# A change to a kernel

A Trainium2 kernel in raw Bass. Each change is traced through the code before it is run; then its result is given, and at the end why.

## The inputs

The reference program's inputs, by name, type and shape:

~~~text
x: float32 [4, 512, 512]
ctx_1024: float32 [4, 512, 256]
L0_attn_weight_qkv: float32 [768, 512]
L0_attn_weight_proj: float32 [512, 512]
L0_xattn_in_proj_w: float32 [512, 256]
L0_xattn_conv_w: float32 [512, 4]
L0_xattn_conv_b: float32 [512]
L0_xattn_x_proj_w: float32 [48, 512]
L0_xattn_dt_proj_w: float32 [512, 16]
L0_xattn_dt_proj_b: float32 [512]
L0_xattn_A_log: float32 [512, 16]
L0_xattn_D: float32 [512]
L0_ffn_lut: float32 [16]
L0_ffn_gate_idx: int32 [1376, 512]
L0_ffn_up_idx: int32 [1376, 512]
L0_ffn_down_idx: int32 [512, 1376]
~~~

## The kernel

This version passes the check below. Parts that the changes do not touch are left out, as marked.

~~~python
import concourse.bass as bass
from concourse import mybir
from contextlib import ExitStack
S, L, H = 4, 512, 512
QT, HD = 4, 32
DM, DI, DS, DR, TAPS = 256, 512, 16, 16, 4
P = 128
LQ = L // S
ET = DI // P
HT = H // P
CR = 4
DR_RING = 8
SR = 3
GR = 4
NB = 4
F = 1376
FT = -(-F // P)
FLAST = F - (FT - 1) * P
EPS = 1e-5
MASKED = -1e30
def decoder_kernel(nc, xT, x, ctxT, wqkvT, wpT, ipT, chan, xpT, dtT, lut, idx, ident_c, headsum_c, spread_c,
                   pick_c, out):
    f32, bf16, i32 = mybir.dt.float32, mybir.dt.bfloat16, mybir.dt.int32
    ALU, ACT, AX = mybir.AluOpType, mybir.ActivationFunctionType, mybir.AxisListType
    x1_scratch = nc.dram_tensor("x1_scratch", [S, L, H], f32, kind="Internal").ap()
    y_scratch = nc.dram_tensor("y_scratch", [S, DI, L], f32, kind="Internal").ap()
    y2_scratch = nc.dram_tensor("y2_scratch", [S, DI, L], f32, kind="Internal").ap()
    c_scratch = nc.dram_tensor("c_scratch", [S, DS, L], f32, kind="Internal").ap()
    x2_scratch = nc.dram_tensor("x2_scratch", [S, L, H], f32, kind="Internal").ap()
    wd_scratch = nc.dram_tensor("wd_scratch", [FT, P, H], f32, kind="Internal").ap()
    top = ExitStack()
    with top:
        def sem(name, ctx=top):
            return ctx.enter_context(nc.semaphore(name))
        ident = top.enter_context(nc.sbuf_tensor("ident", [P, P], f32))
        banks = top.enter_context(nc.psum_tensor("banks", [P, 8, 512], f32))
        stats = top.enter_context(nc.sbuf_tensor("stats", [P, 4, 6], f32))
        meanvar = top.enter_context(nc.sbuf_tensor("meanvar", [P, 4, 2], f32))
        vareps = top.enter_context(nc.sbuf_tensor("vareps", [P, 4], f32))
        rstd = top.enter_context(nc.sbuf_tensor("rstd", [P, 4], f32))
        shift = top.enter_context(nc.sbuf_tensor("shift", [P, 4], f32))
        minus_half = top.enter_context(nc.sbuf_tensor("minus_half", [P, 4], f32))
        layer(nc, top, ident, banks, (stats, meanvar, vareps, rstd, shift, minus_half), xT, x, ctxT, wqkvT, wpT,
              ipT, chan, xpT, dtT, ident_c, x1_scratch, y_scratch, y2_scratch, c_scratch, lut, idx, x2_scratch,
              wd_scratch, out)
def layer(nc, top, ident, banks, ln, xT, x, ctxT, wqkvT, wpT, ipT, chan, xpT, dtT, ident_c, x1_scratch,
          y_scratch, y2_scratch, c_scratch, lut, idx, x2_scratch, wd_scratch, out):
    f32, f32r, i32 = mybir.dt.float32, mybir.dt.float32r, mybir.dt.int32
    ALU, ACT, AX = mybir.AluOpType, mybir.ActivationFunctionType, mybir.AxisListType
    stats, meanvar, vareps, rstd, shift, minus_half = ln
    def sem(name):
        return top.enter_context(nc.semaphore(name))
    NH = 4 * QT
    scan_buffers, row_buffers, ffn_buffers = ExitStack(), ExitStack(), ExitStack()
    with scan_buffers as ctx:
        def sb(name, shape, dt=f32):
            return ctx.enter_context(nc.sbuf_tensor(name, shape, dt))
        wqkv = sb("wqkv", [P, HT, 6 * P])
        wp = sb("wp", [P, QT, H])
        ip = sb("ip", [P, DM // P, DI])
        ch = sb("ch", [P, ET, TAPS + 3 + DS])
        xp_w = sb("xp_w", [P, ET, 3 * DS])
        dt_w = sb("dt_w", [4 * DS, DI])
        ctx_sb = sb("ctx_sb", [P, DM // P, L])
        xT_sb = sb("xT_sb", [P, HT, S, LQ])
        x_sb = sb("x_sb", [P, S, H])
        kv = sb("kv", [P, S, 2 * P])
        prod_a = sb("prod_a", [P, 4, H])
        prod_b = sb("prod_b", [P, 3, H])
        score = sb("score", [P, S, S, NH])
        prob = sb("prob", [P, S, S, NH])
        rowmax = sb("rowmax", [P, S, NH])
        rowsum = sb("rowsum", [P, S, NH])
        rowinv = sb("rowinv", [P, S, NH])
        attT = sb("attT", [P, S, QT, LQ])
        u = sb("u", [P, ET, L])
        delta0, duT0 = sb("delta0", [P, ET, L]), sb("duT0", [P, S, DI])
        bc_dt = sb("bc_dt", [4 * DS, L])
        sb("conv_at", [P, 72])
        conv_in = sb("conv_in", [P, ET, L])
        negA = sb("negA", [P, ET, DS])
        BT = sb("BT", [P, 2, S, DS])
        delta1, duT1 = sb("delta1", [P, ET, L]), sb("duT1", [P, S, DI])
        delta, duT = (delta0, delta1), (duT0, duT1)
        scaled = sb("scaled", [P, SR, S, DI])
        crep = sb("crep", [P, CR, L])
        decay = sb("decay", [P, DR_RING, L])
        state = sb("state", [P, GR, ET, L])
    ROW = HT * L
    with row_buffers as ctx:
        ctx.enter_context(nc.sbuf_tensor("gates_at", [P, 40], f32))
        gate_in = ctx.enter_context(nc.sbuf_tensor("gate_in", [P, 2, ROW], f32))
        rows_in = ctx.enter_context(nc.sbuf_tensor("rows_in", [P, S - 1, 2 * ROW], f32))
    with ffn_buffers as ctx:
        def sb(name, shape, dt=f32):
            return ctx.enter_context(nc.sbuf_tensor(name, shape, dt))
        table = sb("table", [P, 16])
        table_gap = sb("table_gap", [P, 8])
        wait_here = sb("wait_here", [P, 7])
        pool_wait_here = sb("pool_wait_here", [P, 2])
        x2T = sb("x2T", [P, S, 2, HT, L], f32r)
        idx_sb = sb("idx_sb", [P, 3, H], i32)
        bit0 = sb("bit0", [P, 2, H], i32)
        bits = sb("bits", [P, 3, H], i32)
        leaf = sb("leaf", [P, 4, H])
        w32 = sb("w32", [P, 3, H])
        wgu = sb("wgu", [P, 2, 2, 2, H], f32r)
        hT = sb("hT", [P, FT, S * L])
        silu = sb("silu", [P, 2, 512])
        b_rows, c_rows, dt_ones = bc_dt[0:DS, :], bc_dt[DS:2 * DS, :], bc_dt[2 * DS:3 * DS + 1, :]
        log_term = conv_in
        x_last = conv_in
        x_at = lambda c: x_sb if c < S - 1 else x_last
        conv_w = lambda et, j: ch[:, et, j:j + 1]
        conv_b = lambda et: ch[:, et, TAPS:TAPS + 1]
        skip_d = lambda et: ch[:, et, TAPS + 2:TAPS + 3]
        a_log = ch[:, :, TAPS + 3:TAPS + 3 + DS]
        (ip_in, ch_in, ident_in, wqkv_in, wp_in, w_in, ctx_in, xT_in, x_in, negA_ready, setup_done, mask_ready, half_ready,
         inproj_out, xp_ready, tap_ready, u_ready, xproj_out, bc_ready, bt_out, bt_ready, dt_out, abs_ready, expneg_ready, log_ready,
         rounded_ready, rest_ready, base_ready, delta_ready, uT_out,
         uT_ready, deltaT_out, duT_ready, scaled_ready, decay_ready, dbu_out, scan_ready, hc_ready, skip_ready, y_init,
         odd_first, kv_out, kv_ready, q_out, prod_ready, score_ready, max_ready, sub_ready, exp_ready, sum_ready,
         inv_ready, prob_ready, pv_step, att_out, attT_ready, proj_out, res_ready, stat_ready, mv_ready, ve_ready,
         rstd_ready, mean_rstd_ready, shift_ready, x1_ready, c_stored, x1_out, y_out, ysum_out) = [sem(n) for n in (
             "ip_in ch_in ident_in wqkv_in wp_in w_in ctx_in xT_in x_in negA_ready setup_done mask_ready half_ready "
             "inproj_out xp_ready tap_ready u_ready xproj_out bc_ready bt_out bt_ready dt_out abs_ready expneg_ready log_ready rounded_ready rest_ready base_ready delta_ready uT_out "
             "uT_ready deltaT_out duT_ready scaled_ready decay_ready dbu_out scan_ready hc_ready skip_ready y_init "
             "odd_first kv_out kv_ready q_out prod_ready score_ready max_ready sub_ready exp_ready sum_ready "
             "inv_ready prob_ready pv_step att_out attT_ready proj_out res_ready stat_ready mv_ready ve_ready "
             "rstd_ready mean_rstd_ready shift_ready x1_ready c_stored x1_out y_out ysum_out").split()]
        added = [sem(f"added{r}") for r in range(GR)]
        crep_in = [sem(f"crep_in{r}") for r in range(CR)]
        UN = DS * ET
        UNITS = S * UN
        G0 = DS * S - DS // 2
        N_W = 3
        DOWN = (3, 2, 1)
        N_ROW = len(DOWN)
        nth = lambda s: S - 1 - s
        PV = [(i, j) for i in DOWN for j in range(i + 1)]
        N_PV = len(PV)
        pv_done = lambda i: sum(k + 1 for k in DOWN if k >= i)
        DT_JOBS = lambda m: [(kind, m, e + d) for e in (0, 2) for kind in ("dt", "expneg") for d in (0, 1)]
        RAMP_JOBS = ([("in", 0, et) for et in range(ET)] + [("kv", 0, 0), ("xp", 0, 0), ("kv", 0, 1), ("kv", 0, 2)] + DT_JOBS(0)
                     + [("bt", 0, 0), ("kv", 0, 3)] + [("uT", 0, lc) for lc in range(S)] + [("q", 0, 3)]
                     + [("dT", 0, lc) for lc in range(S)] + [("q", 0, 2), ("q", 0, 1)])
        NEXT_AT = {(0, 0): ("in", 0), (0, 1): ("in", 1), (0, 2): ("in", 2), (0, 3): ("in", 3),
                   (4, 2): ("kv", 0), (4, 3): ("kv", 1), (6, 0): ("kv", 2), (6, 1): ("kv", 3),
                   (7, 1): ("uT", 2), (7, 2): ("uT", 3), (8, 0): ("dt", 0), (8, 1): ("dt", 1),
                   (10, 0): ("dt", 2), (10, 1): ("dt", 3), (12, 0): ("q", 3), (12, 1): ("q", 2), (12, 2): ("q", 1),
                   (12, 3): ("dT", 0), (13, 0): ("dT", 1), (13, 1): ("dT", 2), (13, 2): ("dT", 3)}
        ALSO_AT = {(4, 1): ("xp", 0), (6, 1): ("bt", 0), (7, 0): ("uT", 0)}
        THEN_AT = {(7, 0): ("uT", 1)}
        ATT_ORDER = (3, 0, 2, 1)
        ATT_AT = {(3, 0): 3, (3, 1): 0, (4, 1): 2, (6, 0): 1}
        LAST_ATT_AT = {(3, 0): 3, (3, 1): 0, (4, 0): 2, (5, 0): 1}
        att_nth = ATT_ORDER.index
        PROJ_AT = {(14, 1): 3, (14, 2): 2, (14, 3): 1, (15, 0): 0}
        LAST_PROJ_AT = {(5, 1): 3, (5, 3): 2, (6, 1): 1, (6, 3): 0}
        def jobs_of(b, n, et):
            out = []
            att_at = ATT_AT if b + 1 < S else LAST_ATT_AT
            if (n, et) in att_at:
                out.append(("att", b, att_at[n, et]))
            if b + 1 < S:
                for table in (ALSO_AT, NEXT_AT, THEN_AT):
                    if (n, et) in table:
                        kind, i = table[n, et]
                        out.append((kind, b + 1, i))
                        if kind == "dt" and i % 2:
                            out += [("expneg", b + 1, i - 1), ("expneg", b + 1, i)]
            proj_at = PROJ_AT if b + 1 < S else LAST_PROJ_AT
            if (n, et) in proj_at:
                out.append(("proj", b, proj_at[n, et]))
            return out
        ORDERED = RAMP_JOBS + [job for b in range(S) for n in range(DS) for et in range(ET) for job in jobs_of(b, n, et)]
        N_RAMP = len(RAMP_JOBS)
        BANK = [at % 8 if at < N_RAMP else NB + at % (8 - NB) for at in range(len(ORDERED))]
        bank_of = lambda job: BANK[ORDERED.index(job)]
        def group_sum(g):
            if g >= G0:
                return ysum_out, ET * (g - G0) + ET
            if g % DS == 1:
                return odd_first, 16 * (g // DS) + 16
            return added[g % GR], 16 * sum(i % DS != 1 for i in range(g % GR, g + 1, GR))
        y_rows = y_scratch.rearrange("b (p t) l -> p b (t l)", p=P)
        y2_rows = y2_scratch.rearrange("b (p t) l -> p b (t l)", p=P)
        group = lambda g: state[:, g % GR].rearrange("p t l -> p (t l)")
        def freed(job):
            kind, m, i = job
            return {"in": (tap_ready, (TAPS - 1) * (ET * m + i + 1)),
                    "kv": (kv_ready, S * m + i + 1), "q": (prod_ready, N_ROW * m + nth(i) + 1),
                    "xp": (bc_ready, m + 1), "bt": (bt_ready, m + 1), "dt": (base_ready, ET * m + i + 1),
                    "expneg": (delta_ready, ET * m + i + 1), "uT": (uT_ready, S * m + i + 1),
                    "dT": (duT_ready, S * m + i + 1), "att": (attT_ready, S * m + att_nth(i) + 1),
                    "proj": (res_ready, S * m + nth(i) + 1)}[kind]
        def bank_freed(job):
            at = ORDERED.index(job)
            before = [ORDERED[i] for i in range(at) if BANK[i] == BANK[at]]
            return freed(before[-1]) if before else ()
        def ramp_freed(bank):
            return freed([ORDERED[i] for i in range(N_RAMP) if BANK[i] == bank][-1])
        flat_x2T = x2T[:].rearrange("p b s t n -> p (b s t n)")
        flat_h = hT[:].rearrange("p f n -> p (f n)")
        taken = [rows_in[:, b, :] for b in range(S - 1)] + [flat_h[:, 0:2 * ROW]]
        yb = [t[:, 0:ROW].rearrange("p (t l) -> p t l", l=L) for t in taken]
        x1b = [t[:, ROW:2 * ROW].rearrange("p (t h) -> p t h", h=H) for t in taken]
        gate = [gate_in[:, 0, :], gate_in[:, 1, :], gate_in[:, 0, :], flat_h[:, 2 * ROW:3 * ROW]]
        gate = [t.rearrange("p (t h) -> p t h", h=H) for t in gate]
        GATED = {0: 1, 3: 5, 1: 6, 2: 7}
        def x1_tile(b, lt):
            return x1b[b][:, lt, :] if lt < 3 else x_last[:, b, :]
        WD, HG, HTILE = FT * H, 512, FT * P
        wd = [flat_x2T[:, s * WD:(s + 1) * WD].rearrange("p (f n) -> p f n", n=H) for s in range(2)]
        hg = [[flat_x2T[:, 2 * WD + (2 * r + s) * HG:2 * WD + (2 * r + s + 1) * HG] for s in range(2)]
              for r in range(2)]
        flat_wgu = wgu[:].rearrange("p a b c n -> p (a b c n)")
        at_lo = 2 * WD + 4 * HG
        h_hi = [flat_wgu[:, r * HTILE:(r + 1) * HTILE].rearrange("p (f n) -> p f n", n=P) for r in range(2)]
        h_lo = [flat_x2T[:, at_lo + r * HTILE:at_lo + (r + 1) * HTILE].rearrange("p (f n) -> p f n", n=P)
                for r in range(2)]
        res = leaf
        x2_out = [sem(f"x2_out{b}") for b in range(S)]
        x1_in = [sem(f"x1_in{b}") for b in range(S)]
        y_in = [sem(f"y_in{b}") for b in range(S)]
        idx_in = [sem(f"idx_in{c}") for c in range(3)]
        wd_in = [sem(f"wd_in{r}") for r in range(3)]
        (gate_ready, gated, sum_out, stat2_ready, mv2_ready, ve2_ready, rstd2_ready,
         shift2_ready, x2_ready, x2T_out, x2hi_ready, x2lo_ready, lut_in, gap_ready, bits_ready,
         top_ready, leaf_ready, leaf7_ready, mux_ready, whi_ready, wlo_ready, wd_stored, gate_up_out, silu_ready,
         h_ready, wdhi_ready, wdlo_ready, hghi_ready, hglo_ready, group_step, hhi_ready, hlo_ready, down_out, x2_in,
         res4_ready, stat4_ready, mv4_ready, ve4_ready, rstd4_ready, shift4_ready, out_ready, stored) = [
             sem(n) for n in (
                 "gate_ready gated sum_out stat2_ready mv2_ready ve2_ready rstd2_ready "
                 "shift2_ready x2_ready x2T_out x2hi_ready x2lo_ready lut_in gap_ready bits_ready "
                 "top_ready leaf_ready leaf7_ready mux_ready whi_ready wlo_ready wd_stored gate_up_out silu_ready "
                 "h_ready wdhi_ready wdlo_ready hghi_ready hglo_ready group_step hhi_ready hlo_ready down_out x2_in "
                 "res4_ready stat4_ready mv4_ready ve4_ready rstd4_ready shift4_ready out_ready stored").split()]
        TT = S * L // P
        GT = 4
        TB = S * L // 512
        RR = 4
        LEAF_ROLE = [0, 1, 2, 3, 1, 3, 2, 4]
        MUX = [(0, 1, 1), (2, 3, 1), (0, 2, 2), (1, 3, 1), (2, 4, 1), (1, 2, 2), (0, 1, 3)]
        MUX_LEAVES = [2, 4, 4, 6, 7, 7, 7]
        MUX_AFTER = {2: 2, 5: 5, 6: 6}
        LEAF_AFTER = {4: 1, 5: 2, 6: 3}
        LEAF_AFTER_LAST = {1: 5, 2: 4, 3: 6}
        ROLES = [(None, 0, 1, 3, 2), (None, 2, 3, 1, 0)]
        def buffer(role, c, parity):
            return leaf[:, ROLES[parity][role], :] if role else w32[:, c, :]
        HALVES = [(b, (2 * h, 2 * h + 1)) for b in range(S) for h in range(2)]
        def half_bank(k, i):
            return 2 * (k % 4) + i
        ORDER = [("split", 4), ("split", 5), ("norm", 0), ("norm", 1), ("split", 6), ("norm", 2), ("norm", 3),
                 ("norm", 4)]
        for t in range(7, TT):
            ORDER += [("split", t), ("norm", t - 2)]
        ORDER += [("norm", TT - 2), ("norm", TT - 1)]
        with nc.Block() as block:
            @block.sync
            def _(sp):
                def load_ctx(m):
                    if m:
                        sp.wait_ge(inproj_out, ET * m)
                    sp.dma_start(ctx_sb[:], ctxT.rearrange("(t p) (b l) -> p t b l", p=P, b=S)[:, :, m, :])\
                        .then_inc(ctx_in, 16)
                def load_xT(c):
                    if c:
                        sp.wait_ge(q_out, N_ROW * c)
                        sp.wait_ge(kv_out, S * c)
                    for t in range(HT):
                        source = xT.rearrange("(t p) (s c l) -> t p s c l", p=P, s=S, c=S)[t, :, :, c, :]
                        sp.dma_start(xT_sb[:, t], source).then_inc(xT_in, 16)
                def load_x(c):
                    if c == S - 1:
                        sp.wait_ge(delta_ready, ET * S)
                        sp.wait_ge(x_in, 16 * c)
                    elif c:
                        sp.wait_ge(x1_out, 16 * c)
                    sp.dma_start(x_at(c)[:], x.rearrange("s (c p) h -> p s c h", p=P)[:, :, c, :]).then_inc(x_in, 16)
                def store_c(m):
                    sp.wait_ge(bc_ready, m + 1)
                    sp.dma_start(c_scratch[m], c_rows).then_inc(c_stored, 16)
                def repeat_c(g):
                    m, n = divmod(g, DS)
                    if n == 0:
                        sp.wait_ge(c_stored, 16 * (m + 1))
                    if g >= CR:
                        sp.wait_ge(hc_ready, ET * (g - CR) + ET)
                    sp.dma_start(crep[:, g % CR, :], c_scratch[m, n:n + 1, :].to_broadcast([P, L]))\
                        .then_inc(crep_in[g % CR], 16)
                def store_x1(c):
                    sp.wait_ge(x1_ready, S * c + S)
                    sp.dma_start(x1_scratch.rearrange("s (c p) h -> p s c h", p=P)[:, :, c, :], x_sb[:])\
                        .then_inc(x1_out, 16)
                def store_skip(m):
                    sp.wait_ge(skip_ready, ET * m + ET)
                    sp.dma_start(y_rows[:, m], u[:].rearrange("p t l -> p (t l)")).then_inc(y_init, 16)
                def store_first_odd(m):
                    sp.wait_ge(hc_ready, UN * m + 2 * ET)
                    sp.dma_start(y2_rows[:, m], group(DS * m + 1)).then_inc(odd_first, 16)
                def load_idx(f, c):
                    sp.dma_start(idx_sb[:, c, :], idx[f, :, c * H:(c + 1) * H]).then_inc(idx_in[c], 16)
                def next_idx(f, c):
                    sp.wait_ge(mux_ready, f * 21 + 7 * c + 7)
                    load_idx(f + 1, c)
                def store_x2(b):
                    sp.wait_ge(x2_ready, b * 4 + 4)
                    sp.dma_start(x2_scratch[b].rearrange("(t p) h -> p t h", p=P), x1b[b]).then_inc(x2_out[b], 16)
                def store_wd(f):
                    sp.wait_ge(mux_ready, f * 21 + 21)
                    sp.dma_start(wd_scratch[f], w32[:, 2, :]).then_inc(wd_stored, 16)
                def load_row(b):
                    sp.wait_ge(y_out, 16 * b + 16)
                    sp.dma_start(x1b[b][:, 0:3, :], x1_scratch[b].rearrange("(t p) h -> p t h", p=P)[:, 0:3, :])\
                        .then_inc(x1_in[b], 16)
                    sp.dma_start(yb[b], y_scratch[b].rearrange("(p t) l -> p t l", p=P)).then_inc(y_in[b], 16)
# ... lines 319 to 398 left out
            def _(pe):
                mm = nc.tensor.matmul
                def in_proj(m, et, bank):
                    if et == 0:
                        pe.wait_ge(ctx_in, 16 * m + 16)
                    for t in range(DM // P):
                        last = mm(banks[:, bank, :], ip[:, t, et * P:(et + 1) * P], ctx_sb[:, t, :],
                                  start=t == 0, stop=t == DM // P - 1)
                    last.then_inc(inproj_out, 1)
# ... lines 408 to 415 left out
                def project_q(c, s, bank):
                    for t in range(HT):
                        last = mm(banks[:, bank, :], xT_sb[:, t, s, :], wqkv[:, t, 0:QT * P],
                                  start=t == 0, stop=t == HT - 1)
                    last.then_inc(q_out, 1)
                def x_proj(m, bank):
                    pe.wait_ge(w_in, 16 * N_W)
                    pe.wait_ge(u_ready, ET * m + ET)
                    for et in range(ET):
                        last = mm(banks[0:3 * DS, bank, :], xp_w[:, et, :], u[:, et, :],
                                  start=et == 0, stop=et == ET - 1)
                    last.then_inc(xproj_out, 1)
                def b_transposed(m, bank):
                    pe.wait_ge(bc_ready, m + 1)
                    for lc in range(S):
                        last = nc.tensor.transpose(banks[:, bank, lc * DS:(lc + 1) * DS],
                                                   b_rows[:, lc * LQ:(lc + 1) * LQ], ident[0:DS, 0:DS])
                    last.then_inc(bt_out, 1)
                def delta_mm(m, et, bank):
                    pe.wait_ge(bc_ready, m + 1)
                    mm(banks[:, bank, :], dt_w[2 * DS:3 * DS + 1, et * P:(et + 1) * P], dt_ones, start=True, stop=True)\
                        .then_inc(dt_out, 1)
                def u_transposed(m, lc, bank):
                    pe.wait_ge(u_ready, ET * m + ET)
                    for et in range(ET):
                        last = nc.tensor.transpose(banks[:, bank, et * P:(et + 1) * P],
                                                   u[:, et, lc * LQ:(lc + 1) * LQ], ident[:])
                    last.then_inc(uT_out, 1)
                def delta_transposed(m, lc, bank):
                    pe.wait_ge(delta_ready, ET * m + ET)
                    for et in range(ET):
                        last = nc.tensor.transpose(banks[:, bank, et * P:(et + 1) * P],
                                                   delta[m % 2][:, et, lc * LQ:(lc + 1) * LQ], ident[:])
                    last.then_inc(deltaT_out, 1)
# ... lines 450 to 462 left out
                def project(c, s, bank):
                    if s == S - 1 and c == 0:
                        pe.wait_ge(wp_in, 16)
                    pe.wait_ge(attT_ready, S * c + att_nth(s) + 1)
                    for t in range(QT):
                        last = mm(banks[:, bank, :], attT[:, s, t if s else 0, :], wp[:, t, :], start=t == 0, stop=t == QT - 1)
                    last.then_inc(proj_out, 1)
                def do_job(job):
# ... lines 471 to 484 left out
                    elif kind == "bt":
                        b_transposed(m, bank)
                    elif kind == "dt":
                        delta_mm(m, i, bank)
                    elif kind == "uT":
# ... lines 490 to 505 left out
                def state_summed(g, et):
                    if g == G0 and et == 0:
                        pe.wait_ge(res_ready, S * S)
                        pe.wait_ge(attT_ready, S * S)
                    pe.wait_ge(hc_ready, ET * g + et + 1)
                    mm(banks[:, NB + et, :], ident[:], state[:, g % GR, et, :], start=g == G0, stop=False)\
                        .then_inc(ysum_out, 1)
                def rest_summed():
                    pe.wait_ge(y_in[S - 1], 16)
                    for et in range(ET):
                        mm(banks[:, NB + et, :], ident[:], yb[S - 1][:, et, :], start=False, stop=True)\
                            .then_inc(ysum_out, 1)
# ... lines 518 to 585 left out
                def down(bank, f, hi, lo):
                    rows = P if f < FT - 1 else FLAST
                    for n, (h, w) in enumerate(((hi, wd[0]), (hi, wd[1]), (lo, wd[0]))):
                        last = mm(banks[:, bank, :], h[0:rows], w[0:rows, f, :],
                                  start=f == 0 and n == 0, stop=f == FT - 1 and n == 2)
                    return last
# ... lines 592 to 613 left out
            def _(act):
                A = nc.scalar.activation
# ... lines 616 to 623 left out
                def keep_in(m, et):
                    if et == 0 and m:
                        act.wait_ge(u_ready, ET * m)
                        act.wait_ge(delta_ready, ET * m)
                    act.wait_ge(inproj_out, ET * m + et + 1)
                    A(conv_in[:, et, :], banks[:, bank_of(("in", m, et)), :], ACT.Identity, bias=conv_b(et),
                      scale=conv_w(et, TAPS - 1)).then_inc(xp_ready, 1)
                def silu_u(m):
                    if m:
                        act.wait_ge(y_init, 16 * m)
                    for et in range(ET):
                        act.wait_ge(tap_ready, (TAPS - 1) * (ET * m + et + 1))
                        A(u[:, et, :], conv_in[:, et, :], ACT.Silu).then_inc(u_ready, 1)
                    nc.scalar.preload_act_table_set("natural_log_exp_and_others")
                def keep_kv(c, s):
                    if s == 0 and c:
                        act.wait_ge(pv_step, N_PV * c)
                        act.wait_ge(att_out, S * (c - 1) + att_nth(0) + 1)
                    act.wait_ge(kv_out, S * c + s + 1)
                    A(kv[:, s, :], banks[:, bank_of(("kv", c, s)), 0:2 * P], ACT.Copy).then_inc(kv_ready, 1)
# ... lines 644 to 652 left out
                def keep_bt(m):
                    act.wait_ge(bt_out, m + 1)
                    A(BT[:, m % 2].rearrange("p c n -> p (c n)"), banks[:, bank_of(("bt", m, 0)), 0:S * DS], ACT.Copy)\
                        .then_inc(bt_ready, 1)
                def softplus_parts(m, pair):
                    for et in pair:
                        act.wait_ge(dt_out, ET * m + et + 1)
                        if et == 0:
                            act.wait_ge(u_ready, ET * m + ET)
                        A(log_term[:, et, :], banks[:, bank_of(("dt", m, et)), :], ACT.Abs).then_inc(abs_ready, 1)
                    for et in pair:
                        act.wait_ge(abs_ready, ET * m + et + 1)
# ... lines 665 to 672 left out
                def keep_uT(m):
                    if m >= 2:
                        act.wait_ge(scaled_ready, S * DS * (m - 1))
                    for lc in range(S):
                        act.wait_ge(uT_out, S * m + lc + 1)
                        A(duT[m % 2][:, lc, :], banks[:, bank_of(("uT", m, lc)), :], ACT.Copy).then_inc(uT_ready, 1)
                def skip_term(m):
                    act.wait_ge(xproj_out, m + 1)
                    act.wait_ge(uT_out, S * m + S)
                    for et in range(ET):
                        A(u[:, et, :], u[:, et, :], ACT.Copy, scale=skip_d(et)).then_inc(skip_ready, 1)
                def exp_scores(c):
                    act.wait_ge(sub_ready, c + 1)
                    A(prob[:], prob[:], ACT.Exp, scale=float(HD) ** -0.5).then_inc(exp_ready, 1)
# ... lines 687 to 695 left out
                def normalized(c):
                    act.wait_ge(shift_ready, c + 1)
                    for s in range(S):
                        A(x_at(c)[:, s, :], x_at(c)[:, s, :], ACT.Identity, bias=shift[:, s:s + 1], scale=rstd[:, s:s + 1])\
                            .then_inc(x1_ready, 1)
# ... lines 701 to 790 left out
                def norm_apply(k):
                    b, lts = HALVES[k]
                    act.wait_ge(shift2_ready, k + 1)
                    for i, lt in enumerate(lts):
                        A(x1b[b][:, lt, :], banks[:, half_bank(k, i), :], ACT.Identity, bias=shift[:, lt:lt + 1],
                          scale=rstd[:, lt:lt + 1]).then_inc(x2_ready, 1)
# ... lines 797 to 807 left out
                def leaves(f, c, par, js=range(7), first=False):
                    n7 = f * 21 + 7 * c
                    parity = (par + c) % 2
                    act.wait_ge(bits_ready, f * 9 + 3 * c + 1)
                    for j in js:
                        if j == 0:
# ... lines 814 to 820 left out
                        elif not (first and c == 0):
                            act.wait_ge(mux_ready, n7 - 7 + LEAF_AFTER_LAST[j])
                        A(buffer(LEAF_ROLE[j], c, parity), bit0[:, parity, :], ACT.Identity,
                          bias=table[:, 2 * j:2 * j + 1], scale=table_gap[:, j:j + 1]).then_inc(leaf_ready, 1)
                        if j == 3 and c:
# ... lines 826 to 829 left out
                def silus(f, tb):
                    act.wait_ge(gate_up_out, f * 4 + tb + 1)
                    if not isinstance(f, int) or f or tb >= 2:
                        act.wait_ge(h_ready, f * 4 + tb - 1)
                    A(silu[:, tb % 2, :], banks[:, 2 * tb, :], ACT.Silu).then_inc(silu_ready, 1)
                early, late = range(4), range(4, 7)
                gates(0)
                gates(1)
                gates(3)
                gates(2)
                act.wait_ge(gap_ready, 1)
                leaves(0, 0, 0, early, first=True)
                norm_apply(0)
                leaves(0, 0, 0, late, first=True)
                norm_apply(1)
                x2T_hi(0)
                leaves(0, 1, 0, early, first=True)
                norm_apply(2)
                x2T_hi(1)
                leaves(0, 1, 0, late, first=True)
                norm_apply(3)
                x2T_hi(2)
                leaves(0, 2, 0, early, first=True)
                norm_apply(4)
                x2T_hi(3)
                norm_apply(5)
                x2T_hi(4)
                leaves(0, 2, 0, late, first=True)
                norm_apply(6)
                x2T_hi(5)
                norm_apply(7)
                x2T_hi(6)
                x2T_hi(7)
                leaves(1, 0, 1)
                silus(0, 0)
                silus(0, 1)
                leaves(1, 1, 1)
                silus(0, 2)
                leaves(1, 2, 1)
                silus(0, 3)
                def tile(f, par):
                    for c in range(3):
                        leaves(f + 1, c, par)
                        silus(f, c)
                    silus(f, 3)
                with act.Fori(1, FT - 2, 2) as f:
                    tile(f, 0)
                    tile(f + 1, 1)
                tile(FT - 2, 0)
                for tb in range(TB):
                    silus(FT - 1, tb)
                act.wait_ge(h_ready, FT * 4)
                act.wait_ge(gate_up_out, FT * 4)
                for f in range(FT):
                    act.wait_ge(wd_in[f % 3], 16 * (f // 3 + 1))
                    A(wd[0][:, f, :], w32[:, f % 3, :], ACT.Copy).then_inc(wdhi_ready, 1)
                    if f >= 2:
                        act.wait_ge(group_step, f - 1)
                    A(hg[f % 2][0], hT[:, f, 0:GT * P], ACT.Copy).then_inc(hghi_ready, 1)
                for what, t in ORDER:
                    if what == "split":
                        if t >= GT + 2:
                            act.wait_ge(down_out, t - 1)
                        A(h_hi[t % 2], hT[:, :, t * P:(t + 1) * P], ACT.Copy).then_inc(hhi_ready, 1)
                    else:
                        act.wait_ge(shift4_ready, t + 1)
                        A(res[:, t % RR, :], res[:, t % RR, :], ACT.Identity, bias=shift[:, t % 4:t % 4 + 1],
                          scale=rstd[:, t % 4:t % 4 + 1]).then_inc(out_ready, 1)
            @block.vector
            def _(dve):
                V = nc.vector
                def earlier_taps(m, et):
                    dve.wait_ge(xp_ready, ET * m + et + 1)
                    for back in range(1, TAPS):
                        if back > 1:
                            dve.wait_ge(tap_ready, (TAPS - 1) * (ET * m + et) + back - 1)
                        V.scalar_tensor_tensor(conv_in[:, et, back:], banks[:, bank_of(("in", m, et)), 0:L - back],
                                               conv_w(et, TAPS - 1 - back), conv_in[:, et, back:], ALU.mult, ALU.add)\
                            .then_inc(tap_ready, 1)
                def head_products(c, i):
                    buf = prod_a if i in (3, 1) else prod_b
                    if i == S - 1:
                        dve.wait_ge(kv_ready, S * c + S)
                        if c:
                            dve.wait_ge(att_out, S * c)
                    if i < 2:
                        dve.wait_ge(score_ready, N_ROW * c + nth(i + 2) + 1)
                    dve.wait_ge(q_out, N_ROW * c + nth(i) + 1)
                    shape = [P, i + 1, QT, P]
                    V.tensor_tensor(buf[:, 0:i + 1, :].rearrange("p j (t d) -> p j t d", d=P),
                                    banks[:, bank_of(("q", c, i)), :].rearrange("p (t d) -> p t d", d=P).unsqueeze(1)
                                    .to_broadcast(shape),
                                    kv[:, 0:i + 1, 0:P].unsqueeze(2).to_broadcast(shape), ALU.mult)\
                        .then_inc(prod_ready, 1)
                def head_sums(c, i):
                    buf = prod_a if i in (3, 1) else prod_b
                    dve.wait_ge(prod_ready, N_ROW * c + nth(i) + 1)
                    if i == S - 1 and c:
                        dve.wait_ge(sub_ready, c)
                    V.tensor_reduce(score[:, i, 0:i + 1, :], buf[:, 0:i + 1, :].rearrange("p j (h d) -> p j h d", d=HD),
                                    AX.X, ALU.add).then_inc(score_ready, 1)
                def row_maximum(c):
                    dve.wait_ge(score_ready, N_ROW * c + N_ROW)
                    V.tensor_reduce(rowmax[:], score[:].rearrange("p i j h -> p i h j"), AX.X, ALU.max)\
                        .then_inc(max_ready, 1)
                def row_inverse(c):
                    dve.wait_ge(exp_ready, c + 1)
                    V.tensor_reduce(rowsum[:], prob[:].rearrange("p i j h -> p i h j"), AX.X, ALU.add)\
                        .then_inc(sum_ready, 1)
                    dve.wait_ge(sum_ready, c + 1)
                    V.reciprocal(rowinv[:], rowsum[:]).then_inc(inv_ready, 1)
                def softplus(m, pair):
                    x = lambda et: banks[:, bank_of(("dt", m, et)), :]
                    t = lambda et: banks[:, bank_of(("expneg", m, et)), :]
                    full = lambda et: delta[m % 2][:, et, :]
                    for et in pair:
                        if et == 0 and m >= 2:
                            dve.wait_ge(decay_ready, UN * (m - 1))
                        dve.wait_ge(log_ready, ET * m + et + 1)
                        V.tensor_scalar(full(et), t(et), 1.0, -1.0, ALU.add, ALU.add).then_inc(rounded_ready, 1)
                    for et in pair:
                        dve.wait_ge(rounded_ready, ET * m + et + 1)
                        V.tensor_tensor(t(et), t(et), full(et), ALU.subtract).then_inc(rest_ready, 1)
                    for et in pair:
                        V.scalar_tensor_tensor(log_term[:, et, :], x(et), 0.0, log_term[:, et, :], ALU.max, ALU.add)\
                            .then_inc(base_ready, 1)
                    for et in pair:
                        dve.wait_ge(base_ready, ET * m + et + 1)
                        dve.wait_ge(rest_ready, ET * m + et + 1)
                        V.tensor_tensor(full(et), t(et), log_term[:, et, :], ALU.add).then_inc(delta_ready, 1)
                def du_product(m, lc):
                    dve.wait_ge(uT_ready, S * m + lc + 1)
                    dve.wait_ge(deltaT_out, S * m + lc + 1)
                    V.tensor_tensor(duT[m % 2][:, lc, :], banks[:, bank_of(("dT", m, lc)), :], duT[m % 2][:, lc, :],
                                    ALU.mult)\
                        .then_inc(duT_ready, 1)
                def residual(c, s):
                    dve.wait_ge(proj_out, S * c + nth(s) + 1)
                    if s == S - 1:
                        dve.wait_ge(x_in, 16 * c + 16)
                        if c:
                            dve.wait_ge(shift_ready, c)
                    V.tensor_tensor(x_at(c)[:, s, :], banks[:, bank_of(("proj", c, s)), :], x_at(c)[:, s, :], ALU.add)\
                        .then_inc(res_ready, 1)
                    dve.wait_ge(res_ready, S * c + nth(s) + 1)
                    V.bn_stats(stats[:, s, :], x_at(c)[:, s, :]).then_inc(stat_ready, 1)
                    dve.wait_ge(stat_ready, S * c + nth(s) + 1)
                    V.bn_aggr(meanvar[:, s, :], stats[:, s, :]).then_inc(mv_ready, 1)
                def scan(k):
                    g, et = divmod(k, ET)
                    if et == 0 and g >= GR:
                        dve.wait_ge(*group_sum(g - GR))
                    dve.wait_ge(dbu_out, k + 1)
                    dve.wait_ge(decay_ready, k + 1)
                    V.tensor_tensor_scan(state[:, g % GR, et, :], decay[:, k % DR_RING, :], banks[:, k % NB, :], 0.0,
                                         ALU.mult, ALU.add).then_inc(scan_ready, 1)
                def take_bit(k, f, c, parity):
                    if k == 0:
                        dve.wait_ge(idx_in[c], f * 16 + 16)
                    else:
                        if not (isinstance(f, int) and f == 0 and c == 0):
                            dve.wait_ge(mux_ready, f * 21 + 7 * c - 7 + 4 + k)
                    dst = bits[:, k - 1, :] if k else bit0[:, parity, :]
                    V.tensor_scalar(dst, idx_sb[:, c, :], 1 << k, None, ALU.bitwise_and).then_inc(bits_ready, 1)
                def select(f, c, par, steps=range(7), last=False):
                    parity = (par + c) % 2
                    f_next, c_next = (f, c + 1) if c < 2 else (f + 1, 0)
                    for m in steps:
                        kept, other, bit = MUX[m]
                        dve.wait_ge(leaf_ready, f * 21 + 7 * c + MUX_LEAVES[m])
                        if m == 4:
                            dve.wait_ge(leaf7_ready, f * 3 + c + 1)
                        if m in MUX_AFTER:
                            dve.wait_ge(mux_ready, f * 21 + 7 * c + MUX_AFTER[m])
                        if bit == 3:
                            dve.wait_ge(top_ready, f * 3 + c + 1)
                        else:
                            dve.wait_ge(bits_ready, f * 9 + 3 * c + bit + 1)
                        V.memset(wait_here[:, m:m + 1], 0.0)
                        V.copy_predicated(buffer(kept, c, parity), bits[:, bit - 1, :], buffer(other, c, parity))\
                            .then_inc(mux_ready, 1)
                        if m >= 4 and not last:
                            take_bit(m - 4, f_next, c_next, 1 - parity)
                def gate_y(b):
                    dve.wait_ge(gate_ready, {0: 2, 1: 4, 3: 6, 2: 8}[b])
                    dve.wait_ge(y_in[b], 16)
                    if b == S - 1:
                        for et in range(ET):
                            dve.wait_ge(ysum_out, ET * (DS * S - G0) + et + 1)
                            V.tensor_tensor(yb[b][:, et, :], banks[:, NB + et, :], gate[b][:, et, :], ALU.mult)\
                                .then_inc(gated, 1)
                    else:
                        V.tensor_tensor(yb[b], yb[b], gate[b], ALU.mult).then_inc(gated, 1)
                def norm_stats(k):
                    b, lts = HALVES[k]
                    if k == 0:
                        dve.wait_ge(shift_ready, S)
                        dve.wait_ge(x1_ready, S * S)
                    for i, lt in enumerate(lts):
                        dve.wait_ge(sum_out, 2 * k + i + 1)
                        V.bn_stats(stats[:, lt, :], banks[:, half_bank(k, i), :]).then_inc(stat2_ready, 1)
                    for i, lt in enumerate(lts):
                        dve.wait_ge(stat2_ready, 2 * k + i + 1)
                        V.bn_aggr(meanvar[:, lt, :], stats[:, lt, :]).then_inc(mv2_ready, 1)
                    dve.wait_ge(mv2_ready, 2 * k + 2)
                    cols = slice(lts[0], lts[-1] + 1)
                    V.tensor_scalar(vareps[:, cols], meanvar[:, cols, 1], EPS, None, ALU.add).then_inc(ve2_ready, 1)
                def norm_shift(k):
                    cols = slice(HALVES[k][1][0], HALVES[k][1][-1] + 1)
                    dve.wait_ge(rstd2_ready, k + 1)
                    V.scalar_tensor_tensor(shift[:, cols], meanvar[:, cols, 0], -1.0, rstd[:, cols],
                                           ALU.mult, ALU.mult).then_inc(shift2_ready, 1)
                def x2T_lo(k):
                    b, h = divmod(k, 2)
                    for j in range(2):
                        dve.wait_ge(x2hi_ready, 2 * k + j + 1)
                        V.tensor_tensor(x2T[:, b, 1, 2 * j:2 * j + 2, h * 2 * P:(h + 1) * 2 * P],
                                        banks[:, half_bank(k, j), :].rearrange("p (t n) -> p t n", t=2),
                                        x2T[:, b, 0, 2 * j:2 * j + 2, h * 2 * P:(h + 1) * 2 * P].bitcast(f32),
                                        ALU.subtract).then_inc(x2lo_ready, 1)
                def inner(f, tb):
                    dve.wait_ge(silu_ready, f * 4 + tb + 1)
                    V.tensor_tensor(hT[:, f, tb * 512:(tb + 1) * 512], silu[:, tb % 2, :],
                                    banks[:, 2 * tb + 1, :], ALU.mult).then_inc(h_ready, 1)
                V.memset(score[:], MASKED).then_inc(mask_ready, 1)
                dve.wait_ge(mask_ready, 1)
                V.memset(score[:, 0, 0, :], 0.0).then_inc(setup_done, 1)
                V.memset(bc_dt[2 * DS:4 * DS, :], 1.0).then_inc(setup_done, 1)
                dve.wait_ge(ch_in, 16)
                for et in range(ET):
                    earlier_taps(0, et)
                dve.wait_ge(negA_ready, 1)
                V.tensor_scalar(negA[:], negA[:], -1.0, None, ALU.mult).then_inc(setup_done, 1)
                dve.wait_ge(setup_done, 3)
                softplus(0, (0, 1))
                softplus(0, (2, 3))
                head_products(0, 3)
                head_sums(0, 3)
                for lc in range(S):
                    du_product(0, lc)
                head_products(0, 2)
                head_sums(0, 2)
                head_products(0, 1)
                head_sums(0, 1)
                row_maximum(0)
                TAPS_AT = {(1, 2): 0, (1, 3): 1, (2, 0): 2, (2, 1): 3}
                QK_AT = {(11, 2): 3, (11, 3): 2, (12, 1): 1}
                SUMS_AT = {(11, 3): 3, (12, 0): 2, (12, 2): 1}
                DU_AT = {(12, 3): 0, (13, 0): 1, (13, 1): 2, (13, 2): 3}
                RES_AT = {(14, 1): 3, (14, 2): 2, (15, 0): 1, (15, 1): 0}
                LAST_RES_AT = {(5, 2): 3, (6, 0): 2, (6, 2): 1, (7, 0): 0}
                for b in range(S):
                    more = b + 1 < S
                    m = c = b + 1
                    for n in range(DS):
                        for et in range(ET):
                            at = (n, et)
                            scan(UN * b + ET * n + et)
                            if b == 0 and at == (0, 1):
                                row_inverse(0)
                            if more:
                                if at in TAPS_AT:
                                    earlier_taps(m, TAPS_AT[at])
                                if at in QK_AT:
                                    head_products(c, QK_AT[at])
                                if at in SUMS_AT:
                                    head_sums(c, SUMS_AT[at])
                                if at in ((9, 0), (11, 0)):
                                    softplus(m, (0, 1) if n == 9 else (2, 3))
                                if at in DU_AT:
                                    du_product(m, DU_AT[at])
                                if at == (12, 3):
                                    row_maximum(c)
                                if at == (14, 2):
                                    row_inverse(c)
                            res_at = RES_AT if more else LAST_RES_AT
                            if at in res_at:
                                residual(b, res_at[at])
                dve.wait_ge(lut_in, 16)
                pairs = table[:].rearrange("p (j two) -> p j two", two=2)
                V.tensor_tensor(table_gap[:], pairs[:, :, 1], pairs[:, :, 0], ALU.subtract).then_inc(gap_ready, 1)
                for k in range(3):
                    take_bit(k, 0, 0, 0)
                for b in (0, 3, 1, 2):
                    gate_y(b)
                MUXES = [((0, 0), (0, 1, 2)), ((0, 0), (3, 4, 5)), ((0, 0), (6,)), ((0, 1), (0, 1, 2)),
                         ((0, 1), (3, 4, 5, 6)), ((0, 2), (0, 1)), ((0, 2), (2, 3)), ((0, 2), (4, 5, 6))]
                for k in range(2 * S):
                    norm_stats(k)
                    (f, c), steps = MUXES[k]
                    select(f, c, f, steps)
                    norm_shift(k)
                    if k >= 2:
                        x2T_lo(k - 2)
                x2T_lo(6)
                x2T_lo(7)
                select(1, 0, 1)
                inner(0, 0)
                inner(0, 1)
                select(1, 1, 1)
                inner(0, 2)
                select(1, 2, 1)
                inner(0, 3)
                dve.wait_ge(x2_out[S - 1], 16)
                def tile(f, par, last=False):
                    for c in range(3):
                        select(f + 1, c, par, last=last and c == 2)
                        inner(f, c)
                    inner(f, 3)
                with dve.Fori(1, FT - 2, 2) as f:
                    tile(f, 0)
                    tile(f + 1, 1)
                tile(FT - 2, 0, last=True)
                for tb in range(TB):
                    inner(FT - 1, tb)
                for f in range(FT):
                    dve.wait_ge(wdhi_ready, f + 1)
                    V.tensor_tensor(wd[1][:, f, :], w32[:, f % 3, :], wd[0][:, f, :].bitcast(f32), ALU.subtract)\
                        .then_inc(wdlo_ready, 1)
                    dve.wait_ge(hghi_ready, f + 1)
                    V.tensor_tensor(hg[f % 2][1], hT[:, f, 0:GT * P], hg[f % 2][0].bitcast(f32), ALU.subtract)\
                        .then_inc(hglo_ready, 1)
                for what, t in ORDER:
                    if what == "split":
# ... lines 1154 to 1166 left out
                    dve.wait_ge(mv4_ready, t + 1)
                    V.tensor_scalar(vareps[:, j:j + 1], meanvar[:, j, 1:2], EPS, None, ALU.add)\
                        .then_inc(ve4_ready, 1)
                    dve.wait_ge(rstd4_ready, t + 1)
# ... lines 1171 to 1173 left out
            def _(pool):
                G = nc.gpsimd
                def softmax_difference(c):
                    pool.wait_ge(max_ready, c + 1)
                    if c:
                        pool.wait_ge(pv_step, N_PV * c)
                    G.tensor_tensor(prob[:], score[:], rowmax[:].unsqueeze(2).to_broadcast([P, S, S, NH]),
                                    ALU.subtract).then_inc(sub_ready, 1)
                def softmax_quotient(c):
                    pool.wait_ge(inv_ready, c + 1)
                    G.tensor_tensor(prob[:], prob[:], rowinv[:].unsqueeze(2).to_broadcast([P, S, S, NH]), ALU.mult)\
                        .then_inc(prob_ready, 1)
# ... lines 1186 to 1198 left out
                def output_product(k):
                    g, et = divmod(k, ET)
                    if et == 0:
                        pool.wait_ge(crep_in[g % CR], 16 * (g // CR) + 16)
                    pool.wait_ge(scan_ready, k + 1)
                    G.tensor_tensor(state[:, g % GR, et, :], state[:, g % GR, et, :], crep[:, g % CR, :], ALU.mult)\
                        .then_inc(hc_ready, 1)
# ... lines 1206 to 1213 left out
                def add_odd_sum(b):
                    last = min(DS * b + DS, G0)
                    pool.wait_ge(*group_sum(last - 2))
                    pool.wait_ge(*group_sum(last - 1))
                    pool.dma_start(y_rows[:, b], y2_rows[:, b], accum_op=ALU.add, max_dma_last_dim=4 * ET * L)\
                        .then_inc(y_out, 16)
                def norm_factors(c):
                    pool.wait_ge(mv_ready, S * c + S)
                    G.tensor_scalar(vareps[:], meanvar[:, :, 1], EPS, None, ALU.add).then_inc(ve_ready, 1)
                    pool.wait_ge(ve_ready, c + 1)
                    if c:
# ... lines 1225 to 1228 left out
                    pool.wait_ge(mean_rstd_ready, c + 1)
                    G.tensor_scalar(shift[:], shift[:], -1.0, None, ALU.mult).then_inc(shift_ready, 1)
                G.memset(minus_half[:], -0.5).then_inc(half_ready, 1)
                pool.wait_ge(half_ready, 1)
# ... lines 1233 to 1261 left out
                def stage2_rstd(k):
                    b, lts = HALVES[k]
                    cols = slice(lts[0], lts[-1] + 1)
                    pool.wait_ge(ve2_ready, k + 1)
                    pool.wait_ge(*((x2_ready, 2 * k - 2) if k >= 2 else (x1_ready, S * S)))
                    G.tensor_tensor(rstd[:, cols], vareps[:, cols], minus_half[:, cols], ALU.pow)\
                        .then_inc(rstd2_ready, 1)
                def top_and_leaf7(f, c, par):
# ... lines 1270 to 1273 left out
                    G.tensor_tensor(pool_wait_here[:, 0:1], minus_half[:, 0:1], minus_half[:, 0:1], ALU.add)
                    G.tensor_scalar(bits[:, 2, :], idx_sb[:, c, :], 8, None, ALU.is_ge).then_inc(top_ready, 1)
                    pool.wait_ge(bits_ready, f * 9 + 3 * c + 1)
                    G.tensor_tensor(pool_wait_here[:, 1:2], minus_half[:, 0:1], minus_half[:, 0:1], ALU.add)
                    G.tensor_scalar(buffer(4, c, parity), bit0[:, parity, :], table_gap[:, 7:8], table[:, 14:15],
                                    ALU.mult, ALU.add).then_inc(leaf7_ready, 1)
                def low_part(f, c, par):
                    if c:
                        pool.wait_ge(whi_ready, f * 2 + c)
                        G.tensor_tensor(wgu[:, par, c - 1, 1, :], w32[:, c - 1, :],
                                        wgu[:, par, c - 1, 0, :].bitcast(f32), ALU.subtract).then_inc(wlo_ready, 1)
# ... lines 1285 to 1303 left out
                def tile(f, par):
                    for c in range(3):
                        top_and_leaf7(f, c, par)
                        low_part(f, c, par)
# ... lines 1308 to 1319 left out
def kernel(**inputs):
# ... lines 1321 to 1324 left out
    def arr(name):
        return np.asarray(inputs[name])
# ... lines 1327 to 1329 left out
    per_channel = np.concatenate([
        arr("L0_xattn_conv_w"), arr("L0_xattn_conv_b")[:, None], arr("L0_xattn_dt_proj_b")[:, None],
        arr("L0_xattn_D")[:, None], arr("L0_xattn_A_log")], axis=1)
    xp = arr("L0_xattn_x_proj_w")
    def tiles(w):
        return np.concatenate([w, w[:FT * P - F]], axis=0).reshape(FT, P, H)
# ... lines 1336 to 1346 left out
    pick = np.tile(np.eye(32), (3, 1)).astype(ml_dtypes.bfloat16)
# ... lines 1348 to 1366 left out
    for name, a in arrays.items():
        a = arrays[name] = np.ascontiguousarray(a)
        args[name] = nc.dram_tensor(f"in_{name}", a.shape, mybir.dt.from_np(a.dtype), kind="ExternalInput").ap()
    out = nc.dram_tensor("out_0", (S, L, H), mybir.dt.float32, kind="ExternalOutput").ap()
# ... lines 1371 to 1374 left out
~~~

## The check

Each version is built for the chip and then run in the instruction-level simulator with its race detector on. The run must end, and the outputs must be finite and agree with the reference within bounds. A version can fail by a data race, a semaphore race, a deadlock, NaN or inf, wrong values, a read of memory that it has not written, or a refusal by the build. The simulator fills memory that was never written with NaN and refuses most reads of bytes that still belong to an earlier tile.

## Change 1, to the kernel above

~~~diff
--- before.py
+++ after.py
@@ -100,8 +100,8 @@
         pool_wait_here = sb("pool_wait_here", [P, 2])
         x2T = sb("x2T", [P, S, 2, HT, L], f32r)
         idx_sb = sb("idx_sb", [P, 3, H], i32)
-        bit0 = sb("bit0", [P, 2, H], i32)
-        bits = sb("bits", [P, 3, H], i32)
+        bit0 = sb("bit0", [P, 2, H], mybir.dt.int16)
+        bits = sb("bits", [P, 3, H], mybir.dt.int16)
         leaf = sb("leaf", [P, 4, H])
         w32 = sb("w32", [P, 3, H])
         wgu = sb("wgu", [P, 2, 2, 2, H], f32r)
@@ -990,7 +990,7 @@
                         if not (isinstance(f, int) and f == 0 and c == 0):
                             dve.wait_ge(mux_ready, f * 21 + 7 * c - 7 + 4 + k)
                     dst = bits[:, k - 1, :] if k else bit0[:, parity, :]
-                    V.tensor_scalar(dst, idx_sb[:, c, :], 1 << k, None, ALU.bitwise_and).then_inc(bits_ready, 1)
+                    V.tensor_scalar(dst, idx_sb[:, c, :].bitcast(mybir.dt.int16).rearrange('p (n w) -> p n w', w=2)[:, :, 0], 1 << k, None, ALU.bitwise_and).then_inc(bits_ready, 1)
                 def select(f, c, par, steps=range(7), last=False):
                     parity = (par + c) % 2
                     f_next, c_next = (f, c + 1) if c < 2 else (f + 1, 0)
~~~

### Trace

1. Hunk 1 turns `bit0` [P,2,H] and `bits` [P,3,H] from int32 into int16. Hunk 2 makes `take_bit` read the low int16 word of each `idx_sb` element. Every buffer declared after `bits` moves: `leaf`, `w32`, `wgu`, `hT`, `silu`. No semaphore or PSUM bank changes.

2. Values of hunk 2. The int16 view of a 512-element int32 row has 1024 elements; `(n w)` with w=2 and index 0 gives 512 elements of step 2. Indices run 0 to 15, so the low half holds all bits; masks 1, 2 and 4 fit int16. In `top_and_leaf7`, `ALU.is_ge` against 8 gives 0 or 1. The arithmetic closes.

3. Operands. `tensor_scalar` reads and writes SBUF at 2-byte alignment. `copy_predicated` now takes an int16 mask beside fp32 data. Does the builder refuse that? The Trainium skill does not say; this stays a residual doubt, not a finding.

4. Sizes. `bit0` falls from 4096 to 2048 bytes per partition and `bits` from 6144 to 3072. Everything after moves down 5120 bytes. The three ExitStacks close one after another, so scan, row and ffn buffers share one base, and the overlaps need counting.

5. Scan offsets from that base, taking 32-byte padding (`ch` 368 becomes 384): wqkv 0, wp 12288, ip 20480, ch 24576, xp_w 24960, dt_w 25728, ctx_sb 27776, xT_sb 31872, x_sb 40064, kv 48256, prod_a 52352, prod_b 60544, score 66688, prob 67712, three row buffers from 68736, attT 69504, u 77696, delta0 85888, duT0 94080, bc_dt 102272, conv_at 104320, conv_in 104608 to 112800, negA 112800, BT 113056, delta1 113568, duT1 121760, scaled 129952.

6. Old ffn offsets: x2T 160 to 65696, idx_sb to 71840, bit0 to 75936, bits to 82080, leaf to 90272, w32 to 96416, wgu to 112800, hT from 112800. `hT` began exactly where `conv_in` ends, and `wgu[:, 1]` covered `conv_in` exactly. The row buffers also end at 65696, which confirms the padding.

7. New ffn offsets: bit0 71840 to 73888, bits to 76960, leaf to 85152, w32 to 91296, wgu to 107680, hT 107680 to 197792. So the first 5120 bytes of `hT` lie over `conv_in` from byte 3072 of that buffer onward.

8. Is `conv_in` still live when the start of `hT` is first used? `x_last = conv_in`, and `x1_tile(b, 3)` returns `x_last[:, b, :]`, at 104608 + 2048b. For c=3, `normalized` writes the finished x1 rows there; `load_row` fetches only tiles 0 to 2 (`x1b[b][:, 0:3, :]`), so nothing restores tile 3. Row 1 is 106656 to 108704, row 2 to 110752, row 3 to 112800.

9. Who writes the start of `hT`? `taken[3]` is `flat_h[:, 0:2 * ROW]`, so `yb[3]` is 107680 to 115872. `load_row(3)` sends `y_scratch[3]` there. It covers the second half of row 1 and all of rows 2 and 3. Row 0 ends at 106656 and survives.

10. Could the sums read `x_last` first? `GATED = {0: 1, 3: 5, 1: 6, 2: 7}` and DVE runs `for b in (0, 3, 1, 2): gate_y(b)`. `gate_y(3)` waits `y_in[3]` at 16 and `ysum_out` counts that `rest_summed` gives after reading `yb[3]`. The gated data for rows 1 and 2 comes later still, and row 3 is itself. Normalized tile 3 of rows 1, 2 and 3 therefore adds y values, even gated ones, where x1 belongs. The values are finite.

11. Is the `load_row(3)` write ordered behind `normalized(3)`? Its printed wait is only `y_out`. Yet old `yb[3]` already lay over `delta1`, which decays of the last row use, so further waits may stand in the omitted SP lines. Whether they also order ACT's x_last writes cannot be read here. A race is possible, not shown.

12. Others, briefly. `leaf` now covers the tail of attT and most of u; `w32` covers delta0 and the last 736 bytes of u. Their writes follow the gating phase. `wgu[:, 1]` meets x_last rows 0 and 1 only at f=1, after `norm_stats` has consumed those sums. Space shrinks.

13. Weighing: the lost x1 tiles are certain on any legal schedule, since both the load and the DVE gating precede the reads. A write-write race on the same bytes, or a refusal of the int16 mask, ranks below as possible. Forecast: wrong finite output, from `yb[3]` overwriting `x_last`.

Verdict before the run: it gives wrong values (chance of passing: 5 in 100).

### Result

The version failed with a data race.

~~~text
RaceCondition: Single-core race (core 0)
WRITE(hT) without proper synchronization with prior op READ(conv_in) which is Activation instruction #694, but this WRITE is only synchronized with Activation instructions through #690. The current op is SDMA packets on HWDGE queue of SP (qSPDynamicHW) engines 0,1,2,3,4,5,6,7,8,9,10,11,12,13,14,15 (#117 on engine 0).
Prior Instruction I-4801 : ACT Activation out=[dt.float32@gate_in_set+3584:[[4096, 128], [1, 512]]] in=[dt.float32@conv_in_set+512:[[2048, 128], [1, 512]], 0, 1, 0] func=ActivationFunctionType.Silu  update:S[gate_ready]++1
Current Instruction I-269 :  SP DMACopy out=[dt.float32@hT_set:[[22528, 128], [1, 2048]]] in=[dt.float32@y_scratch_set+786432:[[2048, 128], [1, 2048]]] queue=qSPDynamicHW mode=Copy oob_is_err=True cce_op=AluOpType.bypass single_packet=False ant_dge_precooked=True  update:S[y_in3]+=16
~~~

## Trying a fix

Step 9 found the overlap, but step 11 looked at another pair of accesses. The prior instruction, Activation #694, is a Silu that reads `conv_in` from element 512, which is `x_last[:, 1, :]` at bytes 106656 to 108704. It writes `gate_in+3584`, the last quarter of `gate[1]`. The current DMA is `load_row(3)`, which fills the first 2048 elements of `hT`, bytes 107680 to 115872, ordered behind Activation only through #690. They share 107680 to 108704. Both int16 declarations in hunk 1 caused this by shortening the buffers before `hT` by 5120 bytes. A repair must start `hT` at 112800 again. A wait on `gate_ready` alone would leave `x_last` overwritten before the sums. Padding placed right after `bits` also returns `leaf`, `w32` and `wgu` to their old bytes.

~~~diff
--- before.py
+++ after.py
@@ -103,4 +103,5 @@
         bit0 = sb("bit0", [P, 2, H], mybir.dt.int16)
         bits = sb("bits", [P, 3, H], mybir.dt.int16)
+        sb("leaf_at", [P, 1280])
         leaf = sb("leaf", [P, 4, H])
         w32 = sb("w32", [P, 3, H])
~~~

The 1280 fp32 pad adds 5120 bytes, so `leaf` starts at 82080 and `hT` at 112800, past `conv_in`; total space equals the passing version's. `bits` now lies at 73888 to 76960, inside `attT`. DVE and Pool write it after the last projections: `residual` waits `proj_out`, and `norm_factors(3)` waits `mv_ready`. The remaining risk is how `copy_predicated` treats an int16 mask, which the early stop may have hidden. Chance of passing: 88 in 100.

The patched version passed the check.

The run confirms that parting `hT` from `conv_in` cures the race and that the int16 masks pass; the patched version was not run on a chip. It adds no order and gives up only the 5120 bytes saved. Pads of 2048 bytes after `bit0` and 3072 after `bits` would serve too. The try's "must start `hT` at 112800 again" is too strict: this race needs only that the bytes `load_row(3)` fills and `x_last` lie apart, which a later start of `hT` or another place for either would also give; none of these was run. That the sums read `x_last`, and that `norm_factors(3)` precedes Pool's `bits` writes, rests on left-out lines, so both are likely.

## Why change 1 failed

The deciding rule is the detector's, stated in the message: a write must be ordered behind an earlier read of the same bytes. Before the change, only the boundary between `conv_in` and `hT` kept this load and this Silu apart.

A chip is exposed too. The Trainium skill's architecture page calls unsynchronised access by independent engines to the same memory a real hazard; here a gate could be made from y data.

The trace in hindsight. Step 13 went wrong: "certain on any legal schedule, since both the load and the DVE gating precede the reads". It took the late sums for the only readers of `x_last`. The activation program calls `gates(1)`, and `gate_y` waits for `gate_ready` before it multiplies. The body of `gates` is not printed, but the calls, `x1_tile` and `gate_ready` pointed to x1 reads by ACT before the gating.

Step 11 asked only whether the load was ordered behind the writes of `normalized(3)`, and never behind later reads. That question, with `y_out` as the sole printed wait in `load_row`, made the race the first failure to expect. The detector reports it before outputs are compared.

Steps 7 to 9 hold and found the true overlap. Step 12's "Their writes follow the gating phase" is not shown for the DVE gating: the printed waits between the last `gates` call on ACT and the first writes of `leaves` are `gap_ready` and `bits_ready`, which DVE signals before any `gate_y`. The same step says that `w32` covers `delta0`; it covers only the first 5408 of its 8192 bytes.

The doubt of step 3 is settled for the check: the patched version keeps the int16 mask and passes. The wrong sums that the trace forecast were not reached; the patched version does not have the overlap of `hT` with `conv_in`.

To carry over. When a change alters the size of a buffer in a kernel that overlays closed allocation scopes, recompute the offset of every later buffer. For each new overlap, check that every write of the new contents is ordered behind all earlier reads and writes of the old contents, on every engine and DMA queue, before forecasting wrong values.
